# Layer-0 start-up order on VectorE: the one-hot quads of the first two tiles against the neighbour-feature evacuation, with the matching TensorE prologue condition

A Trainium2 kernel in raw Bass, reviewed for correctness before it was run.

## The reference

~~~python
import numpy as np
import jax
import jax.numpy as jnp
def _softmax(x, axis=-1):
    return jax.nn.softmax(x, axis=axis)
def _gelu(x):
    return jax.nn.gelu(x, approximate=True)
def _silu(x):
    return jax.nn.silu(x)
def _sigmoid(x):
    return jax.nn.sigmoid(x)
def _layernorm(x, axis=-1, eps=1e-05):
    m = jnp.mean(x, axis=axis, keepdims=True)
    v = jnp.var(x, axis=axis, keepdims=True)
    return (x - m) / jnp.sqrt(v + eps)
def _scatter_add(tgt, idx, src, axis=0):
    return tgt.at[idx].add(src)
def _segment_sum(src, seg, n):
    return jax.ops.segment_sum(src, seg, n)
kernel_name = 'mk_gnn_preln_d2_gnn_r32_5f2463'
def setup_inputs(seed: int=0):
    np.random.seed(seed)
    _w = jnp.asarray
    def _rec_inputs():
        import jax
        import jax.numpy as jnp
        _gk = jax.random.key(seed)
        x = -0.0003713 + 1 * jax.random.normal(jax.random.fold_in(_gk, 1), (3125, 128), jnp.float32)
        _s = jax.random.randint(jax.random.fold_in(_gk, 2), (50000,), 0, 3125, jnp.int32)
        _d = jax.random.randint(jax.random.fold_in(_gk, 3), (50000,), 0, 3125, jnp.int32)
        _loop = jnp.arange(3125, dtype=jnp.int32)
        src = jnp.concatenate([_s, _d, _loop])
        dst = jnp.concatenate([_d, _s, _loop])
        _o = jnp.argsort(dst, stable=True)
        src = src[_o]
        dst = dst[_o]
        edge_weight = jax.random.uniform(jax.random.fold_in(_gk, 12), (103125,), jnp.float32, 0.0, 0.999999)
        return (x, src, dst, edge_weight)
    x, src, dst, edge_weight = _rec_inputs()
    def _L0_gnn_setup():
        import jax, jax.numpy as jnp
        import numpy as np
        N_NODES = 3125
        TAU = 1.0
        key = jax.random.key(seed)
        ks = jax.random.split(key, 7)
        in_c, out_c = (128, 128)
        E = 50000
        x = jax.random.normal(ks[0], (N_NODES, in_c), dtype=jnp.float32)
        edge_index = jax.random.randint(ks[1], (2, E), 0, N_NODES, dtype=jnp.int64)
        time_diffs = jax.random.uniform(ks[2], (E,), dtype=jnp.float32)
        sc = 1.0 / np.sqrt(in_c)
        W_S_w = jax.random.uniform(ks[3], (out_c, in_c), jnp.float32, -sc, sc)
        W_S_b = jax.random.uniform(ks[4], (out_c,), jnp.float32, -sc, sc)
        W_N_w = jax.random.uniform(ks[5], (out_c, in_c), jnp.float32, -sc, sc)
        W_N_b = jax.random.uniform(ks[6], (out_c,), jnp.float32, -sc, sc)
        return {'x': x, 'edge_index': edge_index, 'time_diffs': time_diffs, 'W_S_w': W_S_w, 'W_S_b': W_S_b, 'W_N_w': W_N_w, 'W_N_b': W_N_b}
    _L0_gnn_all = _L0_gnn_setup()
    _L0_gnn_in = {k: v for k, v in _L0_gnn_all.items() if k in ('W_S_w', 'W_S_b', 'W_N_w', 'W_N_b')}
    del _L0_gnn_all
    def _L1_gnn_setup():
        import jax, jax.numpy as jnp
        import numpy as np
        N, E, D_IN, D_OUT = (3125, 25000, 128, 128)
        key = jax.random.key(seed)
        ks = jax.random.split(key, 11)
        s = 1.0 / np.sqrt(D_IN)
        return {'x': jax.random.normal(ks[0], (N, D_IN), jnp.float32), 'edge_index': jax.random.randint(ks[1], (2, E), 0, N, jnp.int64), 'Wq': jax.random.normal(ks[2], (D_IN, D_OUT), jnp.float32) * s, 'bq': jax.random.normal(ks[3], (D_OUT,), jnp.float32) * 0.01, 'Wk': jax.random.normal(ks[4], (D_IN, D_OUT), jnp.float32) * s, 'bk': jax.random.normal(ks[5], (D_OUT,), jnp.float32) * 0.01, 'Wv': jax.random.normal(ks[6], (D_IN, D_OUT), jnp.float32) * s, 'bv': jax.random.normal(ks[7], (D_OUT,), jnp.float32) * 0.01, 'Ws': jax.random.normal(ks[8], (D_IN, D_OUT), jnp.float32) * s, 'bs': jax.random.normal(ks[9], (D_OUT,), jnp.float32) * 0.01}
    _L1_gnn_all = _L1_gnn_setup()
    _L1_gnn_in = {k: v for k, v in _L1_gnn_all.items() if k in ('Wq', 'bq', 'Wk', 'bk', 'Wv', 'bv', 'Ws', 'bs')}
    del _L1_gnn_all
    return {'x': x, 'src': src, 'dst': dst, 'edge_weight': edge_weight, 'L0_gnn_W_S_w': _L0_gnn_in['W_S_w'], 'L0_gnn_W_S_b': _L0_gnn_in['W_S_b'], 'L0_gnn_W_N_w': _L0_gnn_in['W_N_w'], 'L0_gnn_W_N_b': _L0_gnn_in['W_N_b'], 'L1_gnn_Wq': _L1_gnn_in['Wq'], 'L1_gnn_bq': _L1_gnn_in['bq'], 'L1_gnn_Wk': _L1_gnn_in['Wk'], 'L1_gnn_bk': _L1_gnn_in['bk'], 'L1_gnn_Wv': _L1_gnn_in['Wv'], 'L1_gnn_bv': _L1_gnn_in['bv'], 'L1_gnn_Ws': _L1_gnn_in['Ws'], 'L1_gnn_bs': _L1_gnn_in['bs']}
def reference(x, src, dst, edge_weight, L0_gnn_W_S_w, L0_gnn_W_S_b, L0_gnn_W_N_w, L0_gnn_W_N_b, L1_gnn_Wq, L1_gnn_bq, L1_gnn_Wk, L1_gnn_bk, L1_gnn_Wv, L1_gnn_bv, L1_gnn_Ws, L1_gnn_bs):
    import jax
    import jax.numpy as jnp
    def _L0_gnn_ref(x, edge_index, time_diffs, W_S_w, W_S_b, W_N_w, W_N_b):
        import jax, jax.numpy as jnp
        import numpy as np
        N_NODES = 3125
        TAU = 1.0
        row, col = (edge_index[0], edge_index[1])
        self_features = x @ W_S_w.T + W_S_b
        neighbor_features = x[col] @ W_N_w.T + W_N_b
        time_weights = jnp.exp(-time_diffs / TAU)[:, None]
        weighted = neighbor_features * time_weights
        aggregated = jax.ops.segment_sum(weighted, row, num_segments=N_NODES)
        return jax.nn.relu(self_features + aggregated)
    def _L1_gnn_ref(x, edge_index, Wq, bq, Wk, bk, Wv, bv, Ws, bs):
        import jax, jax.numpy as jnp
        import numpy as np
        N, E, D_IN, D_OUT = (3125, 25000, 128, 128)
        src, dst = (edge_index[0], edge_index[1])
        n = x.shape[0]
        d = Wq.shape[1]
        q = x @ Wq + bq
        k = x @ Wk + bk
        v = x @ Wv + bv
        scale = 1.0 / d ** 0.5
        logits = jnp.sum(q[dst] * k[src], axis=-1) * scale
        m = jax.ops.segment_max(logits, dst, num_segments=n)
        ex = jnp.exp(logits - m[dst])
        denom = jax.ops.segment_sum(ex, dst, num_segments=n)
        alpha = ex / denom[dst]
        agg = jax.ops.segment_sum(alpha[:, None] * v[src], dst, num_segments=n)
        out = agg + x @ Ws + bs
        return jax.nn.elu(out)
    edge_index = jnp.stack([src, dst])
    h = jnp.maximum(_layernorm(x, axis=-1), 0.0)
    x = x + _L0_gnn_ref(h, edge_index, edge_weight, L0_gnn_W_S_w, L0_gnn_W_S_b, L0_gnn_W_N_w, L0_gnn_W_N_b)
    h = jnp.maximum(_layernorm(x, axis=-1), 0.0)
    x = x + _L1_gnn_ref(h, edge_index, L1_gnn_Wq, L1_gnn_bq, L1_gnn_Wk, L1_gnn_bk, L1_gnn_Wv, L1_gnn_bv, L1_gnn_Ws, L1_gnn_bs)
    return x
_drawn_inputs = setup_inputs
def setup_inputs(seed=0):
    import zlib
    import numpy as np
    out = dict(_drawn_inputs(seed))
    spreads = {}
    factors = {'L0_gnn_W_S_b': 6.314,
     'L1_gnn_Wq': 8.0,
     'L1_gnn_bq': 200.0,
     'L1_gnn_Wk': 8.0,
     'L1_gnn_bk': 200.0,
     'L1_gnn_bv': 23.578,
     'L1_gnn_bs': 22.398}
    for name, (base, spread) in spreads.items():
        noise = np.random.default_rng([zlib.crc32(name.encode()), seed]).standard_normal(out[name].shape)
        drawn = base * np.exp(spread * noise) if base else spread * noise
        out[name] = jnp.asarray(drawn.astype(out[name].dtype))
    for name, factor in factors.items():
        out[name] = (out[name] * factor).astype(out[name].dtype)
    return out
~~~

## The kernel before

This version passed the check below.

Parts that the change does not touch are left out, as marked.

~~~python
from contextlib import ExitStack
import numpy as np
import concourse.bass as bass
from concourse import mybir
ALU = mybir.AluOpType
ACT = mybir.ActivationFunctionType
AX = mybir.AxisListType.X
F32 = mybir.dt.float32
BF16 = mybir.dt.bfloat16
I32 = mybir.dt.int32
P = 128
N = 3125
D = 128
E = 103125
NT = -(-N // P)
NP = NT * P
EPS = 1e-5
CHUNK = 256
NCH = -(-E // CHUNK)
EP = NCH * CHUNK
EC = EP // P
PAD_NODE = 1 << 20
TAIL = P
SLOTS = 64
WIN = SLOTS + 1
REC = 8
R_LO, R_HI, R_W = 2, 3, 4
QN = 32
NQ = NP // (2 * QN)
NB = -(-NQ // 4)
NW = 2 * NB
WG = [(0, 4), (4, 6), (10, 6), (16, 6), (22, 4)]
EARLY = 3
KEYS = 2 * NT
KD = NT
GP = 8
NG = QN // GP
FIELDS = 5
F_KEY, F_LO, F_W = 0, 1, 2
assert sum(n for _, n in WG) == NW and all(n % 2 == 0 for _, n in WG)
assert EC * P == EP and NQ % 2 == 0 and GP * KEYS <= 512 and 2 * SLOTS == P
BIG = 2.0 ** 100
SMALL = 2.0 ** 60
PC = [(a, min(4, NT - a)) for a in range(0, NT, 4)]
NPC = len(PC)
SLOTS0 = 2 * NG
assert NPC < SLOTS0 and NPC % 2 == 1 and NT % 2 == 1
HC = 5
NC = NT // HC
CW = HC * P
assert NC * HC == NT
SG = [(0, 7), (7, 6), (13, 6), (19, 6)]
NSG = len(SG)
RING = 4
LOOP_FROM, LOOPS = 3, (NT - 4) // RING
LOOP_TO = LOOP_FROM + LOOPS * RING
STEPS = NT + 3
assert sum(n for _, n in SG) == NT and NSG % 2 == 0 and LOOP_TO < NT
TG = [(a, min(4, NT - a)) for a in range(0, NT, 4)]
FD = 640
NF = NP // FD
FH = FD // 2
def build_gnn(nc, x, dst, dst_next, dst_rows, samples, src, edge_weight, ids, consts, slow_iota,
              ws_t, wn_t, wq, wk, wv, wskip, b_s, b_n, bq, bk, bv, b_skip, out):
    outer = ExitStack()
    with outer:
        def sem(name):
            return outer.enter_context(nc.semaphore(name))
        def sb(stack, name, shape, dt=F32):
            return stack.enter_context(nc.sbuf_tensor(name, shape, dt))
        records = nc.dram_tensor("records", (EP + TAIL, REC), BF16).ap()
        gt = nc.dram_tensor("gt", (NT, P, NT, P), F32).ap()
        wt = nc.dram_tensor("wt", (NT, P, NT, P), F32).ap()
        bank = [outer.enter_context(nc.psum_tensor(f"bank{i}", [P, 2, 512], F32)) for i in range(4)]
# ... lines 75 to 91 left out
        WS_, WN_, WQ_, WK_, WV_, WX_ = range(6)
# ... lines 93 to 100 left out
        s_idx = sem("s_idx")
        s_chunk = [sem(f"s_chunk{g}") for g in range(len(WG))]
        s_over = sem("s_over")
        s_id = sem("s_id")
# ... lines 105 to 109 left out
        s_start = sem("s_start")
        s_win = [sem(f"s_win{g}") for g in range(len(WG))]
        s_xin = sem("s_xin")
        s_bad = sem("s_bad")
# ... lines 114 to 242 left out
        def _(sp):
# ... lines 244 to 263 left out
            sp.wait_ge(s_recst, 32)
            for s, n in ((groups, 2 * NG), (evacs, 4), (st[0], 16), (st[1], 16), (turned, NPC + 1), (l0_ev, 2),
                         (l0_mm, 2), (l0_add, NPC + 2), (masked, 2), (num_ready, RING), (mbc_ready, 1), (sub_done, 2 * NSG),
                         (p_done, RING * NSG), (pre_ready, 2), (out_ready, 2), (out_st[0], 16), (out_st[1], 16),
                         (fs_used, 1), (fs_ev, 4), (fs_free, 1)):
# ... lines 269 to 272 left out
            def load_w(t, v):
                tile = sp.snap(t) if not isinstance(t, int) else t
                sp.wait_ge(turned, NPC * t + 1)
                sp.dma_start(wst[:, v, :, :].rearrange("p h n -> p (h n)"),
                             wt[bass.ds(tile, 1), :, :, :].rearrange("b p h n -> (b p) (h n)")).then_inc(fs_wl[v], 16)
# ... lines 278 to 296 left out
            with sp.Else():
                def store_tile(i, v):
                    tile = sp.snap(i * 2 + v)
                    sp.wait_ge(evacs, 4 + (i * 2 + v + 1) * (4 * NG))
                    sp.dma_start(gt[bass.ds(tile, 1), :, :, :].rearrange("b p h n -> (b p) (h n)"),
                                 gst[:, v, :, :].rearrange("p h n -> p (h n)")).then_inc(st[v], 16)
# ... lines 303 to 309 left out
            def load_g(t, v):
                tile = t if isinstance(t, int) else sp.snap(t)
                sp.wait_ge(p_done, (t + 1) * NSG)
                sp.dma_start(gl_sb[:, v, :], gt[bass.ds(tile, 1), :, :, :].rearrange("b p h n -> (b p) (h n)")).then_inc(gl[v], 16)
# ... lines 314 to 316 left out
            def store_rows(t, u):
                sp.wait_ge(out_ready, 2 + t + 1)
                if isinstance(t, int):
                    rows = min(P, N - t * P)
                    sp.dma_start(out[t * P:t * P + rows, :], res[0:rows, u, :]).then_inc(out_st[u], 16)
                else:
                    sp.dma_start(out[bass.ds(sp.snap(t * P), P), :], res[:, u, :]).then_inc(out_st[u], 16)
            load_g(RING, 0)
# ... lines 325 to 396 left out
        def _(act):
# ... lines 398 to 417 left out
            act.wait_ge(s_ln, 3)
            for n, (a, k) in enumerate(TG):
                for t in range(a, a + k):
                    ins = nc.scalar.activation(kt3[:, t, :], xs[:, t, :], ACT.Relu, bias=nmean[:, t:t + 1],
                                               scale=mean[:, t:t + 1])
                ins.then_inc(s_xn, 1)
            def copy_turned():
                for n, (a, k) in enumerate(TG):
                    act.wait_ge(s_tp, n + 1)
                    nc.scalar.copy(hT[:, a * P:(a + k) * P], ps(n % 2)[:, 0:k * P]).then_inc(s_hT, 1)
# ... lines 428 to 445 left out
            def act_hv(s, w):
                act.wait_ge(s_hnev, len(TG))
                act.wait_ge(l0_mm, NPC * s + 1)
                nc.scalar.copy(hvb[:, w, :], hv[:, bass.ds(s, 1), :].rearrange("p t f -> p (t f)")).then_inc(hvb_ready, 1)
            def act_piece(s, w, j):
                n = PC[j][1] * P
                at = (w + j) % 2
                act.wait_ge(turned, NPC + 1 + NPC * s + j + 1)
                act.wait_ge(l0_mm, NPC * s + j + 1)
                nc.scalar.copy(wsb[:, at, 0:n], ps(4 + at)[:, 0:n]).then_inc(l0_ev, 1)
            with act.If(slow):
# ... lines 457 to 466 left out
                def act_turn(s, w):
                    act_hv(s, w)
                    for j in range(NPC):
                        act_piece(s, w, j)
                with act.Fori(0, NT // 2) as i:
# ... lines 472 to 474 left out
            with act.Else():
                def evacuate(t, v, uses, j):
                    u, g = j // NG, j % NG
                    if j == 0:
                        act.wait_ge(st[v], uses * 16 + 16)
                        act.wait_ge(turned, NPC * t + 1)
                    act.wait_ge(groups, 2 * NG + t * SLOTS0 + j + 1)
                    def place(buf):
                        half = buf[:, v, :, u * 2 * QN:(u + 1) * 2 * QN].rearrange("p h (s n) -> p n s h", s=2)
# ... lines 484 to 487 left out
                    nc.scalar.copy(place(wst), pairs(2 + g % 2)).then_inc(evacs, 1)
                def act_tile(t, v, uses, before):
                    for j in range(SLOTS0):
                        evacuate(t, v, uses, j)
                        if before and j == 0:
                            act_hv(t - 1, 1 - v)
                        if before and j < NPC:
                            act_piece(t - 1, 1 - v, j)
                act_tile(0, 0, 0, False)
                with act.Fori(0, NT // 2) as i:
                    act_tile(i * 2 + 1, 1, i, True)
                    act_tile(i * 2 + 2, 0, i + 1, True)
                act_hv(NT - 1, 0)
                for j in range(NPC):
                    act_piece(NT - 1, 0, j)
            end_stage(act, 2)
# ... lines 504 to 553 left out
        def _(dve):
# ... lines 555 to 559 left out
            V = nc.vector
# ... lines 561 to 619 left out
                dve.wait_ge(s_win[g], 16 * n)
                step(V.tensor_tensor(valid[:, a:a + n, :], win32[:, a:a + n, 0:SLOTS, 0],
                                     nid[:, a:a + n].unsqueeze(2).to_broadcast([P, n, SLOTS]), ALU.is_equal))
                V.tensor_tensor(over[:, a:a + n], win32[:, a:a + n, SLOTS, 0], nid[:, a:a + n], ALU.is_equal).then_inc(s_over, 1)
                blocks = slice(a // 2, (a + n) // 2)
                V.tensor_tensor(xin_field(F_KEY)[:, blocks], win_field(R_HI)[:, blocks],
                                valid[:].rearrange("p (b s) e -> p b s e", s=2)[:, blocks], ALU.mult).then_inc(s_xin, 1)
                for f, cell in ((F_LO, R_LO), (F_W, R_W), (F_W + 1, R_W + 1), (F_W + 2, R_W + 2)):
                    V.tensor_copy(xin_field(f)[:, blocks], win_field(cell)[:, blocks]).then_inc(s_xin, 1)
            for g in range(EARLY):
                open_windows(g)
            for g in range(EARLY, len(WG)):
                open_windows(g)
            dve.wait_ge(s_over, len(WG))
            step(V.tensor_reduce(bad[:, 1:2], over[:], AX, ALU.add))
            V.tensor_reduce(badsum[:], bad[:], AX, ALU.add).then_inc(s_bad, 1)
            dve.wait_ge(s_badsum, 1)
            V.tensor_scalar(flag[:], ps(6)[0:1, 0:1], 1.0, None, ALU.min).then_inc(s_flag, 1)
            dve.wait_ge(s_flag, 1)
            slow = dve.value_load(flag[0:1, 0:1], min_val=0, max_val=1)
            end_stage(dve, 1)
            def neighbours(n):
                a, k = TG[n]
                dve.wait_ge(s_hn, n + 1)
                V.tensor_tensor(hv[:, a:a + k, :], ps(4 + n % 2)[:, 0:k * D].rearrange("p (t f) -> p t f", f=D),
                                brow[:, 0:1, :].to_broadcast([P, k, D]), ALU.add).then_inc(s_hnev, 1)
            def dve_piece(s, w, j):
                a, n = PC[j]
                at = (w + j) % 2
                dve.wait_ge(l0_mm, 2 + NPC * s + j + 1)
                dve.wait_ge(l0_add, NPC * s + j + 3)
                cols = slice(a * P, (a + n) * P)
                V.tensor_tensor(kT[:, cols], kT[:, cols], ps(6 + at)[:, 0:n * P], ALU.add).then_inc(l0_add, 1)
            def tiles(d):
                return slice(d * HC, (d + 1) * HC)
            def rows_in(i):
                return pair(i)[:, 0:CW].rearrange("p (t f) -> p t f", f=D)
            def statistics(d):
                flat = xs[:, tiles(d), :].rearrange("p t f -> p (t f)")
                dve.wait_ge(r_turned, d + 1)
                V.scalar_tensor_tensor(out=flat, in0=pair(0)[:, 0:CW], scalar=0.0, in1=flat, op0=ALU.max,
                                       op1=ALU.add).then_inc(ln_step, 1)
                dve.wait_ge(ln_step, d * 3 + 1)
                for j in range(HC):
                    ins = V.bn_stats(stats[:, j, :], xs[:, d * HC + j, :])
                ins.then_inc(ln_step, 1)
                dve.wait_ge(ln_step, d * 3 + 2)
                for j in range(HC):
                    ins = V.bn_aggr(mv[:, j, :], stats[:, j, :])
                ins.then_inc(ln_step, 1)
            def inverse(d):
                inv, shift = (ln_c[:, d % 2, r, :] for r in range(2))
                dve.wait_ge(ln_std, d + 1)
                V.reciprocal(inv, inv).then_inc(ln_inv, 1)
                dve.wait_ge(ln_inv, d + 1)
                V.scalar_tensor_tensor(out=shift, in0=mv[:, :, 0], scalar=-1.0, in1=inv, op0=ALU.mult,
                                       op1=ALU.mult).then_inc(ln_done, 1)
            def dve_last_tile():
                for j in range(NPC):
                    dve_piece(NT - 1, 0, j)
                    if j == 2:
                        statistics(0)
            with dve.If(slow):
                dve.wait_ge(fs_load, 64)
                V.tensor_copy(f_dst[:], f_i[:, 0, :]).then_inc(fs_cvt, 1)
                V.tensor_copy(f_src[:], f_i[:, 1, :]).then_inc(fs_cvt, 1)
                V.tensor_copy(f_snum[:], f_dnum[:, 0:P]).then_inc(fs_cvt, 1)
                dve.wait_ge(fs_cvt, 3)
                dve.wait_ge(fs_exp, 1)
                def next_numbers(t, by):
                    V.tensor_scalar(t[:], t[:], float(by), None, ALU.add).then_inc(fs_num, 1)
                    dve.wait_ge(fs_num, 1)
                    dve.sem_clear(fs_num)
                with dve.Fori(0, NF):
                    with dve.Fori(0, NT):
                        with dve.Fori(0, EC) as t:
                            dve.wait_ge(fs_used, 1)
                            dve.sem_clear(fs_used)
                            V.tensor_scalar(f_oh[:], f_snum[:], f_src[:, bass.ds(t, 1)], None, ALU.is_equal).then_inc(fs_oh, 1)
                            V.tensor_scalar(f_od[:, 0, :], f_dnum[:], f_dst[:, bass.ds(t, 1)], None,
                                            ALU.is_equal).then_inc(fs_oh, 1)
                            V.tensor_scalar(f_od[:, 1, :], f_dnum[:], f_dst[:, bass.ds(t, 1)], f_w[:, bass.ds(t, 1)],
                                            ALU.is_equal, ALU.mult).then_inc(fs_oh, 1)
                        next_numbers(f_snum, P)
                    next_numbers(f_snum, -NP)
                    next_numbers(f_dnum, FD)
                for n in range(len(TG)):
                    neighbours(n)
                dve.wait_ge(acc_ev, NPC)
                with dve.Fori(0, NT // 2) as i:
                    for w in range(2):
                        for j in range(NPC):
                            dve_piece(i * 2 + w, w, j)
                dve_last_tile()
            with dve.Else():
                def quad(t, u, pieces):
                    q = t * 2 + u
                    dve.wait_ge(groups, (q + 1) * NG)
                    def along(f, n):
                        return xt[:, f:f + 1, bass.ds(q * QN, QN)].to_broadcast([P, n, QN])
                    V.tensor_tensor(oh_key[:, u, 0, :, :], along(F_KEY, KEYS), key_tab[:], ALU.is_equal).then_inc(onehot, 1)
                    V.tensor_tensor(oh_lo[:, u, :, :], along(F_LO, P), lo_tab[:], ALU.is_equal).then_inc(onehot, 1)
                    if pieces:
                        dve_piece(*pieces[0])
                    dve.wait_ge(onehot, t * 8 + u * 4 + 1)
                    for w, n in ((0, KEYS), (1, KD)):
                        V.tensor_tensor(oh_key[:, u, 1 + w, 0:n, :], oh_key[:, u, 0, 0:n, :], along(F_W + w, n),
                                        ALU.mult).then_inc(onehot, 1)
                    for piece in pieces[1:]:
                        dve_piece(*piece)
                def dve_tile(t, v, before, two_before):
                    quad(t, 0, [(t - 2, v, j) for j in range(3, NPC)] if two_before else [])
                    quad(t, 1, [(t - 1, 1 - v, j) for j in range(3)] if before else [])
                dve.wait_ge(s_tab, 2)
                dve_tile(0, 0, False, False)
                for n in range(len(TG)):
                    neighbours(n)
                dve.wait_ge(acc_ev, NPC)
                dve_tile(1, 1, True, False)
                with dve.Fori(1, NT // 2) as i:
                    dve_tile(i * 2, 0, True, True)
                    dve_tile(i * 2 + 1, 1, True, True)
                dve_tile(NT - 1, 0, True, True)
                for j in range(3, NPC):
                    dve_piece(NT - 2, 1, j)
                dve_last_tile()
            end_stage(dve, 2)
            V.tensor_scalar(bcol[:, 3:4], bcol[:, 1:2], float(D) ** -0.5, None, ALU.mult).then_inc(s_qb, 1)
            inverse(0)
            for d in range(NC):
                if d + 1 < NC:
                    statistics(d + 1)
                dve.wait_ge(v_mm, d + 1)
                V.tensor_tensor(vals[:, tiles(d), 0:D], rows_in(3), brow[:, 1:2, :].to_broadcast([P, HC, D]),
                                ALU.add).then_inc(proj_v, 1)
                if d + 1 < NC:
                    inverse(d + 1)
                dve.wait_ge(skip_mm, d + 1)
                V.tensor_tensor(hT3[:, tiles(d), :], rows_in(3), brow[:, 2:3, :].to_broadcast([P, HC, D]),
                                ALU.add).then_inc(proj_v, 1)
            end_stage(dve, 3)
            def mask(t, v, g):
                a, n = SG[g]
                dve.wait_ge(s_ready, t * NSG + g + 1)
                V.tensor_tensor(sm[:, v, a * P:(a + n) * P], score_bank(g)[:, 0:n * P],
                                gl_sb[:, v, a * P:(a + n) * P], ALU.min).then_inc(masked, 1)
            def weigh(t, v, g):
                a, n = SG[g]
                dve.wait_ge(exp_done, t * NSG + g + 1)
                part = sm[:, v, a * P:(a + n) * P]
                V.scalar_tensor_tensor(out=part, in0=gl_sb[:, v, a * P:(a + n) * P], scalar=0.0, in1=part,
                                       op0=ALU.max, op1=ALU.mult).then_inc(p_done, 1)
            def dve_step(t, v, turn):
                now, before, two, three = live(t), live(t - 1), live(t - 2), live(t - 3)
                v2, u3 = (v - 2) % RING, (v - 3) % 2
                if now:
                    dve.wait_ge(gl[v], turn * 16 + 16)
                    dve.wait_ge(num_ready, t + 1)
                    mask(t, v, 0)
                if before:
                    dve.wait_ge(mt_ready, t)
                    V.tensor_reduce(mcol[:], ps(6)[:, 0:P], AX, ALU.max).then_inc(m_ready, 1)
                if two:
                    weigh(t - 2, v2, 0)
                if before:
                    dve.wait_ge(m_ready, t)
                    V.tensor_scalar(diag[:], ident[:], mcol[:, 0:1], None, ALU.mult).then_inc(dg_ready, 1)
                if three:
                    dve.wait_ge(num_ready, RING + t - 2)
                    V.tensor_scalar(rden[:, u3, :], ps(4 + u3)[:, D:D + 1], 1.0, None, ALU.max).then_inc(rd_ready, 1)
                if now:
                    mask(t, v, 1)
                if three:
                    dve.wait_ge(rd_ready, 2 * (t - 3) + 1)
                    V.reciprocal(rden[:, u3, :], rden[:, u3, :]).then_inc(rd_ready, 1)
                if two:
                    weigh(t - 2, v2, 1)
                if now:
                    mask(t, v, 2)
                if three:
                    dve.wait_ge(rd_ready, 2 * (t - 3) + 2)
                    dve.wait_ge(out_ready, t - 3 + 1)
                    V.scalar_tensor_tensor(out=pre[:, u3, :], in0=ps(4 + u3)[:, 0:D], scalar=rden[:, u3, :],
                                           in1=hT[:, bass.ds((t - 3) * P, P)], op0=ALU.mult,
                                           op1=ALU.add).then_inc(pre_ready, 1)
                if two:
                    weigh(t - 2, v2, 2)
                if now:
                    mask(t, v, 3)
                if two:
                    weigh(t - 2, v2, 3)
                if now:
                    dve.wait_ge(masked, 2 + (t + 1) * NSG)
                    V.tensor_reduce(mx[:], sm[:, v, :].rearrange("p (h d) -> p d h", d=P), AX, ALU.max).then_inc(mx_ready, 1)
            for t in range(LOOP_FROM):
                dve_step(t, t % RING, 0)
            with dve.Fori(0, LOOPS) as i:
                for k in range(RING):
                    dve_step(i * RING + LOOP_FROM + k, (LOOP_FROM + k) % RING, i + (LOOP_FROM + k) // RING)
            for t in range(LOOP_TO, STEPS):
                dve_step(t, t % RING, t // RING)
        @block.tensor
        def _(pe):
            T = nc.tensor
            pe.wait_ge(s_id, 2)
            for n, (a, k) in enumerate(TG):
                pe.wait_ge(s_xn, n + 1)
                if n >= 2:
                    pe.wait_ge(s_hT, n - 1)
                for j in range(k):
                    ins = T.transpose(ps(n % 2)[:, j * P:(j + 1) * P], kt3[:, a + j, :], ident[:])
                ins.then_inc(s_tp, 1)
            def turn_windows(g):
                a, n = WG[g]
                pe.wait_ge(s_xin, (g + 1) * FIELDS)
                for b in range(a // 2, (a + n) // 2):
                    if b >= 2:
                        pe.wait_ge(s_xtev, b - 1)
                    for f in range(FIELDS):
                        ins = T.transpose(ps(4 + b % 2).bitcast(BF16)[:, f * P:(f + 1) * P], xin[:, b, f, :], ident_b[:])
                    ins.then_inc(s_xt, 1)
            for g in range(EARLY):
                turn_windows(g)
            pe.wait_ge(s_wts, 16 * 12)
            for g in range(EARLY, len(WG)):
                turn_windows(g)
            pe.wait_ge(s_bad, 1)
            pe.wait_ge(s_init, 5)
            T.matmul(ps(6)[0:1, 0:1], badsum[:], ones[:, 0:1], start=True, stop=True).then_inc(s_badsum, 1)
            pe.wait_ge(s_flag, 1)
            slow = pe.value_load(flag[0:1, 0:1], min_val=0, max_val=1)
            end_stage(pe, 1)
            for j, (a, k) in enumerate(PC):
                if j >= 2:
                    pe.wait_ge(acc_ev, j - 1)
                T.matmul(ps(6 + j % 2)[:, 0:k * P], wts[:, WS_, :], hT[:, a * P:(a + k) * P], start=True,
                         stop=True).then_inc(acc_mm, 1)
            def neighbours_mm(n):
                a, k = TG[n]
                if n >= 2:
                    pe.wait_ge(s_hnev, n - 1)
                for j in range(k):
                    ins = T.matmul(ps(4 + n % 2)[:, j * D:(j + 1) * D], hT[:, (a + j) * P:(a + j + 1) * P], wts[:, WN_, :],
                                   start=True, stop=True)
                ins.then_inc(s_hn, 1)
            neighbours_mm(0)
            neighbours_mm(1)
            def pe_turn(s, w, j):
                a, n = PC[j]
                at = (w + j) % 2
                pe.wait_ge(l0_ev, NPC * s + j + 1)
                for h in range(n):
                    ins = T.transpose(ps(4 + at)[:, h * P:(h + 1) * P], wst[:, w, a + h, :], ident[:])
                ins.then_inc(turned, 1)
            def pe_product(s, w, j):
                n = PC[j][1] * P
                at = (w + j) % 2
                if j == 0:
                    pe.wait_ge(hvb_ready, s + 1)
                pe.wait_ge(l0_ev, 2 + NPC * s + j + 1)
                pe.wait_ge(l0_add, NPC + NPC * s + j + 1)
                T.matmul(ps(6 + at)[:, 0:n], hvb[:, w, :], wsb[:, at, 0:n], start=True, stop=True).then_inc(l0_mm, 1)
            def turn_sums(d):
                if d >= 1:
                    pe.wait_ge(ln_step, d * 3 - 2)
                for j in range(HC):
                    a = (d * HC + j) * P
                    ins = T.transpose(pair(0)[:, j * P:(j + 1) * P], kT[:, a:a + P], ident[:])
                ins.then_inc(r_turned, 1)
            def pe_last(j):
                if j == 4:
                    pe.wait_ge(l0_add, NPC + 2 + NPC * (NT - 1) + 2)
                    turn_sums(0)
            with pe.If(slow):
                def edge_column(first, tiles_before=None):
                    pe.wait_ge(fs_oh, 3)
                    pe.sem_clear(fs_oh)
                    if first:
                        pe.wait_ge(fs_ev, tiles_before * 4 + 4)
                    for k in range(2):
                        for a in range(2):
                            ins = T.matmul(ps(2 * k + a)[:, 0:FH], f_oh[:], f_od[:, k, a * FH:(a + 1) * FH], start=first,
                                           stop=False, skip_group_check=True)
                    ins.then_inc(fs_used, 1)
                with pe.Fori(0, NF) as c:
                    with pe.Fori(0, NT) as h:
                        edge_column(True, c * NT + h)
                        with pe.Fori(1, EC):
                            edge_column(False)
                        pe.drain().then_inc(fs_mm, 1)
                def pe_tile_slow(s, w, uses, last=False):
                    pe.wait_ge(fs_wl[w], uses * 16 + 16)
                    for j in range(NPC + 1):
                        if j < NPC:
                            pe_turn(s, w, j)
                        if j >= 1:
                            pe_product(s, w, j - 1)
                        if last:
                            pe_last(j)
                for n in range(2, len(TG)):
                    neighbours_mm(n)
                pe.wait_ge(acc_ev, NPC)
                with pe.Fori(0, NT // 2) as i:
                    pe_tile_slow(i * 2, 0, i)
                    pe_tile_slow(i * 2 + 1, 1, i)
                pe_tile_slow(NT - 1, 0, NT // 2, last=True)
            with pe.Else():
                def pe_group(t, j):
                    u, g = j // NG, j % NG
                    if g == 0:
                        pe.wait_ge(onehot, t * 8 + 4 + 4 * u)
                        pe.wait_ge(pool_part, t * 4 + 2 + 2 * u)
                    pe.wait_ge(evacs, (t * SLOTS0 + j) * 2 + 2)
                    for n in range(GP):
                        p = g * GP + n
                        lo = oh_lo[:, u, :, p]
                        for w in range(3):
                            T.matmul(ps(2 + g % 2)[:, n * KEYS:(n + 1) * KEYS], lo, oh_key[:, u, 1 + w, :, p],
                                     start=w == 0, stop=w == 2)
                        ins = T.matmul(ps(g % 2)[:, n * KEYS:(n + 1) * KEYS], lo, oh_key[:, u, 0, :, p],
                                       start=True, stop=True)
                    ins.then_inc(groups, 1)
                def pe_layer0(s, w, j):
                    if j == 0:
                        pe.wait_ge(evacs, 4 + (s + 1) * 2 * SLOTS0)
                    if j < NPC:
                        pe_turn(s, w, j)
                    if j >= 1:
                        pe_product(s, w, j - 1)
                def pe_tile(t, v):
                    for j in range(SLOTS0):
                        pe_group(t, j)
                        pe_layer0(t - 1, 1 - v, j)
                for j in range(SLOTS0):
                    pe_group(0, j)
                    if 2 <= j - 2 < len(TG):
                        neighbours_mm(j - 2)
                neighbours_mm(len(TG) - 1)
                pe.wait_ge(acc_ev, NPC)
                with pe.Fori(0, NT // 2) as i:
                    pe_tile(i * 2 + 1, 1)
                    pe_tile(i * 2 + 2, 0)
                for j in range(SLOTS0):
                    pe_layer0(NT - 1, 0, j)
                    pe_last(j)
            end_stage(pe, 2)
            def across(i, w, done):
                for a, n in ((0, 4 * P), (4 * P, CW - 4 * P)):
                    ins = T.matmul(pair(i)[:, a:a + n], wts[:, w, :], hc[:, a:a + n], start=True, stop=True)
                ins.then_inc(done, 1)
            def down(i, w, done):
                for j in range(HC):
                    ins = T.matmul(pair(i)[:, j * D:(j + 1) * D], hc[:, j * P:(j + 1) * P], wts[:, w, :], start=True, stop=True)
                ins.then_inc(done, 1)
            for d in range(NC):
                if d + 1 < NC:
                    turn_sums(d + 1)
                pe.wait_ge(xn_ready, d + 1)
                for j in range(HC):
                    ins = T.transpose(pair(1)[:, j * P:(j + 1) * P], xn[:, d % 2, j, :], ident[:])
                ins.then_inc(xn_turned, 1)
                pe.wait_ge(hc_ready, d + 1)
                if d >= 1:
                    pe.wait_ge(proj_a, d * 2)
                    pe.wait_ge(proj_v, d * 2)
                across(2, WK_, k_mm)
                down(3, WV_, v_mm)
                pe.wait_ge(proj_a, d * 2 + 1)
                across(2, WQ_, q_mm)
                pe.wait_ge(proj_v, d * 2 + 1)
                down(3, WX_, skip_mm)
            end_stage(pe, 3)
            def scores(t, g):
                a, n = SG[g]
                pe.wait_ge(masked, t * NSG + g + 1)
                for j in range(n):
                    ins = T.matmul(score_bank(g)[:, j * P:(j + 1) * P], kT[:, (a + j) * P:(a + j + 1) * P],
                                   qT[:, bass.ds(t * P, P)], start=True, stop=True)
                ins.then_inc(s_ready, 1)
            def values(t, v, g):
                a, n = SG[g]
                pe.wait_ge(p_done, RING * NSG + t * NSG + g + 1)
                if g == 0:
                    pe.wait_ge(pre_ready, t + 1)
                for h in range(a, a + n):
                    ins = T.matmul(ps(4 + v % 2)[:, 0:D + 1], sm[:, v, h * P:(h + 1) * P], vals[:, h, :], start=h == 0,
                                   stop=h == NT - 1)
                if g == NSG - 1:
                    ins.then_inc(num_ready, 1)
            def pe_step(t, v):
                now, before, two = live(t), live(t - 1), live(t - 2)
                following = live(t + 1)
                if before:
                    pe.wait_ge(mx_ready, t)
                    T.transpose(ps(6)[:, 0:P], mx[:], ident[:]).then_inc(mt_ready, 1)
                if now:
                    scores(t, 2)
                if two:
                    values(t - 2, (v - 2) % RING, 0)
                if before:
                    pe.wait_ge(dg_ready, t)
                    pe.wait_ge(mbc_ready, t)
                    T.matmul(ps(7)[:, 0:P], ones[:], diag[:], start=True, stop=True).then_inc(mb_ready, 1)
                if now:
                    scores(t, 3)
                if two:
                    values(t - 2, (v - 2) % RING, 1)
                if following:
                    scores(t + 1, 0)
                if two:
                    values(t - 2, (v - 2) % RING, 2)
                if following:
                    scores(t + 1, 1)
                if two:
                    values(t - 2, (v - 2) % RING, 3)
            scores(0, 0)
            scores(0, 1)
            for t in range(LOOP_FROM):
                pe_step(t, t % RING)
            with pe.Fori(0, LOOPS) as i:
                for k in range(RING):
                    pe_step(i * RING + LOOP_FROM + k, (LOOP_FROM + k) % RING)
            for t in range(LOOP_TO, STEPS):
                pe_step(t, t % RING)
def _layout(a, pad, value):
    return np.concatenate([a, np.full((pad,) + a.shape[1:], value, a.dtype)])
def kernel(x, src, dst, edge_weight, L0_gnn_W_S_w, L0_gnn_W_S_b, L0_gnn_W_N_w, L0_gnn_W_N_b, L1_gnn_Wq, L1_gnn_bq,
           L1_gnn_Wk, L1_gnn_bk, L1_gnn_Wv, L1_gnn_bv, L1_gnn_Ws, L1_gnn_bs):
    import concourse.bacc as bacc
    from concourse.bass_utils import run_bass_kernel_spmd
    dst_p = _layout(np.asarray(dst), EP - E + 1, PAD_NODE)
    r = np.arange(P)
    ids = np.stack([4 * 2 * QN * (k // 2) + 2 * QN * (r // QN) + QN * (k % 2) + r % QN for k in range(NW)], 1)
    keys = np.where((r[:, None] >= SLOTS) == (np.arange(KEYS)[None] >= NT), np.arange(KEYS)[None] % NT + 1, -1)
    consts = np.concatenate([np.broadcast_to(r, (P, P)), np.eye(P), keys], 1)
    arrays = {
        "x": np.asarray(x),
        "dst": dst_p[:EP],
        "dst_next": dst_p[1:EP + 1],
        "dst_rows": dst_p[:EP].reshape(NCH, CHUNK),
        "samples": dst_p[:EP:CHUNK][None, :],
        "src": _layout(np.asarray(src), EP - E, 0),
        "edge_weight": _layout(np.asarray(edge_weight), EP - E, 0),
        "ids": ids.astype(np.float32),
        "consts": consts.astype(np.float32),
        "slow_iota": np.broadcast_to(np.arange(FD), (P, FD)).astype(np.float32),
# ... lines 1066 to 1073 left out
    arrays = {k: np.ascontiguousarray(v) for k, v in arrays.items()}
    nc = bacc.Bacc("TRN2", target_bir_lowering=False, num_devices=1)
    args = {k: nc.dram_tensor(f"in_{k}", v.shape, mybir.dt.from_np(v.dtype), kind="ExternalInput").ap()
            for k, v in arrays.items()}
    out = nc.dram_tensor("out_0", (N, D), F32, kind="ExternalOutput").ap()
# ... lines 1079 to 1082 left out
~~~

## The change

The change builds the one-hot tables of tile 1's first quad before VectorE starts to evacuate the neighbour projections, so that TensorE finds the operands of `pe_group(1, 0)` ready when it leaves the prologue. The first two tiles are written out as explicit `quad` calls, so `dve_tile` loses its `before` and `two_before` flags and serves only the steady state. On TensorE the prologue condition is rewritten as `j >= NG`, which shows its link to the number of groups per quad.

~~~diff
--- before.py
+++ after.py
@@ -726,21 +726,23 @@
                         V.tensor_tensor(oh_key[:, u, 1 + w, 0:n, :], oh_key[:, u, 0, 0:n, :], along(F_W + w, n),
                                         ALU.mult).then_inc(onehot, 1)
                     for piece in pieces[1:]:
                         dve_piece(*piece)
-                def dve_tile(t, v, before, two_before):
-                    quad(t, 0, [(t - 2, v, j) for j in range(3, NPC)] if two_before else [])
-                    quad(t, 1, [(t - 1, 1 - v, j) for j in range(3)] if before else [])
+                def dve_tile(t, v):
+                    quad(t, 0, [(t - 2, v, j) for j in range(3, NPC)])
+                    quad(t, 1, [(t - 1, 1 - v, j) for j in range(3)])
                 dve.wait_ge(s_tab, 2)
-                dve_tile(0, 0, False, False)
+                quad(0, 0, [])
+                quad(0, 1, [])
+                quad(1, 0, [])
                 for n in range(len(TG)):
                     neighbours(n)
                 dve.wait_ge(acc_ev, NPC)
-                dve_tile(1, 1, True, False)
+                quad(1, 1, [(0, 0, j) for j in range(3)])
                 with dve.Fori(1, NT // 2) as i:
-                    dve_tile(i * 2, 0, True, True)
-                    dve_tile(i * 2 + 1, 1, True, True)
-                dve_tile(NT - 1, 0, True, True)
+                    dve_tile(i * 2, 0)
+                    dve_tile(i * 2 + 1, 1)
+                dve_tile(NT - 1, 0)
                 for j in range(3, NPC):
                     dve_piece(NT - 2, 1, j)
                 dve_last_tile()
             end_stage(dve, 2)
@@ -951,9 +953,9 @@
                         pe_group(t, j)
                         pe_layer0(t - 1, 1 - v, j)
                 for j in range(SLOTS0):
                     pe_group(0, j)
-                    if 2 <= j - 2 < len(TG):
+                    if j >= NG:
                         neighbours_mm(j - 2)
                 neighbours_mm(len(TG) - 1)
                 pe.wait_ge(acc_ev, NPC)
                 with pe.Fori(0, NT // 2) as i:
~~~

## The check

The check is the build for the chip, then a run in the instruction-level simulator with its race detector on. The run must end, and the outputs must be finite and agree with the reference within bounds. The ways it can end:

A. it passes
B. a data race: two accesses to the same memory (SBUF, PSUM or DRAM) that nothing orders, a PSUM bank conflict among them
C. a semaphore race: a wait that different increments can meet, or an increment or clear that is not ordered with a wait and can change what the wait sees
D. deadlock or hang: instructions wait on each other for ever, whether the build finds the cycle, the simulator stops, or the run times out
E. NaN or inf turns up in an output or on the way
F. wrong values: finite, but they differ from the reference by more than the check allows
G. a read of memory that was never written or still holds another tile's data, or an access out of bounds
H. the build refuses the kernel: no space, an operand or instruction that the hardware rules do not allow, or a check of the builder such as low-precision accumulation
I. the chip stops the program with an error

## The review, before the run

Constants: NT = 25, NG = 4, SLOTS0 = 8, NPC = len(TG) = 7. `groups` starts at 8, `evacs` at 4, `l0_ev` at 2 and `turned` at 8.

**TensorE condition.** `2 <= j - 2 < len(TG)` with j in 0..7 selects j = 4..7. `j >= NG` selects the same, so the TensorE program is unchanged.

**Pieces.** The old `dve_tile(1, 1, True, False)` gave `quad(1, 0, [])` and `quad(1, 1, [(0, 0, j)…])`. The new calls pass the same arguments. The loop and the last tile keep both piece lists. Safe.

**Deadlock.** `quad(1, 0)` has q = 2 and waits for `groups` ≥ 12, which is `pe_group(0, 0..3)`.
- Those groups need `onehot` ≥ 4 from `quad(0, 0)`, Pool's part, and `evacs` up to 8 from ACT's slots 0 and 1.
- The first TensorE wait on `s_hnev` is in `neighbours_mm(2)`, after `pe_group(0, 4)`. That group needs `onehot` ≥ 8, already given by `quad(0, 1)`.
- ACT's `act_tile(0, 0, 0, False)` does not wait on `s_hnev`. No cycle.

**One-hot buffers.** `quad(1, 0)` overwrites the u = 0 half. `groups` ≥ 12 proves that its four readers finished, while `pe_group(0, 4..7)` reads u = 1. Safe.

**Semaphore counts.** `onehot` still rises by 4 per quad, in the same order and from one engine. `s_hn` and `s_hnev` are unchanged.

**PSUM ps(4) and ps(5): the place of least trust.** `neighbours_mm(n)` writes `ps(4 + n % 2)` and VectorE's `neighbours(n)` reads it. Layer 0 then reuses both banks: `pe_turn` transposes into `ps(4 + at)`. The last reads are n = 5 in ps(5) and n = 6 in ps(4). The first new writes are `pe_turn(0, 0, 0)` into ps(4) and `pe_turn(0, 0, 1)` into ps(5).

TensorE's waits before `pe_turn(0, 0, 0)` are these:
- `neighbours_mm(6)` waits for `s_hnev` ≥ 5, which covers n = 0..4 only.
- `acc_ev` ≥ 7 comes from ACT ahead of its tile-0 evacuations. It cannot depend on the late neighbours, since those evacuations are needed to reach them.
- `pe_group(1, 0)` waits for `onehot` ≥ 12, `pool_part` ≥ 6 and `evacs` ≥ 18.
- `pe_layer0(0, 0, 0)` waits for `evacs` ≥ 20, met by ACT's tile 0 alone (4 + 16).
- `pe.wait_ge(l0_ev, NPC * s + j + 1)` asks for 1, and the initial value is 2.

Before the change, `onehot` reached 12 only in `quad(1, 0)`, which followed all seven `neighbours`. That wait therefore also proved ps(4) and ps(5) drained. Now `quad(1, 0)` runs first, `onehot` reaches 12 earlier, and the proof is gone.

No other wait replaces it. ACT's `act.wait_ge(s_hnev, len(TG))` sits in `act_hv`, which reaches TensorE through `hvb_ready` in `pe_product(0, 0, 0)`. That comes after both `pe_turn(0, 0, 0)` and `pe_turn(0, 0, 1)`. `pe_group(1, 1)` between them waits only for `evacs` ≥ 20 in addition.

So VectorE's read of ps(4)[:, 0:128] in `neighbours(6)` and TensorE's transposes into ps(4)[:, 0:512] are unordered, and ps(5) is in the same state against `neighbours(5)`. The Trainium skill's PSUM page says that a TensorE write meeting a VectorE read in one bank and quadrant raises a collision error and can return wrong data.

In time, the 32 matmuls of `pe_group(1, 0)` and ACT's backlog probably let `neighbours(6)` finish first. The values may well come out right, but a detector that goes by ordering should still report the pair.

**Others.** `xt` for q = 2 is complete before the stage-1 barrier, as for q = 0. `hv` is consumed only through `act_hv`, which has its wait. `kT` pieces still follow `acc_ev` ≥ 7. No arithmetic, shape or dtype changes.

Chances: A 11, B 82, C 2, D 2, E 0, F 1, G 1, H 0, I 1.

Forecast: B

## The result

The version failed with a data race.

~~~text
PsumBankConflict: PSUM bank conflict (core 0): PE WRITE(bank2) and the earlier DVE READ(bank2) both use PSUM bank 4, partitions 0-31, and nothing orders them: the earlier instruction is DVE instruction #147 and engine PE is only synchronized with DVE instructions through #145. Two engines may not access one 2048-byte PSUM bank within the same 32-partition quadrant at the same time, reads included and whether or not their bytes overlap (here partitions 0-127 on DVE and 0-127 on PE): the bank is one single-ported RAM per partition and the hardware does not arbitrate. On trn2 the NEFF runs to completion and NRT reports TRAINIUM_NC_ERROR_TYPE_PSUM_COLLISION (NRT_EXEC_COMPLETED_WITH_ERR, code 1004), a colliding read can return corrupted data and a colliding Activation or DVE write is mostly dropped; measured for every pairing of a PE write, an Activation read or write and a DVE read or write in one block, clean across quadrants and across banks. Order the two with a semaphore wait, or put them on different banks. (neuron-cc's scheduler fences such pairs, in a pass concourse does not run; Tile serializes the accesses to each PSUM bank.)
Prior Instruction I-2163 : DVE TensorTensor wait:S[s_hn]>=7 out=[dt.float32@hv_set+3072:[[3200, 128], [1, 128]]] in=[dt.float32@bank2_set:[[1024, 128], [1, 128]], dt.float32@brow_set:[[384, 128], [1, 128]]] op=AluOpType.add  update:S[s_hnev]++1
Current Instruction I-3864 :  PE Matmult wait:S[l0_ev]>=R[PE_tmp_3861] out=[dt.float32@bank2_set:[[1024, 128], [1, 128]]] in=[dt.float32@ident_set:[[128, 128], [1, 128]], dt.float32@wst_set:[[6400, 128], [1, 128]]] start_tensor_calc=True stop_tensor_calc=True is_transpose=True tile_size=(128, 128) tile_position=(0, 0) 
~~~

## The repair

A later version passed the same check. Against the failing version:

~~~diff
--- before.py
+++ after.py
@@ -915,18 +915,19 @@
                         if j < NPC:
                             pe_turn(s, w, j)
                         if j >= 1:
                             pe_product(s, w, j - 1)
                         if last:
                             pe_last(j)
                 for n in range(2, len(TG)):
                     neighbours_mm(n)
                 pe.wait_ge(acc_ev, NPC)
+                pe.wait_ge(s_hnev, len(TG))
                 with pe.Fori(0, NT // 2) as i:
                     pe_tile_slow(i * 2, 0, i)
                     pe_tile_slow(i * 2 + 1, 1, i)
                 pe_tile_slow(NT - 1, 0, NT // 2, last=True)
             with pe.Else():
                 def pe_group(t, j):
                     u, g = j // NG, j % NG
                     if g == 0:
                         pe.wait_ge(onehot, t * 8 + 4 + 4 * u)
@@ -952,18 +953,19 @@
                     for j in range(SLOTS0):
                         pe_group(t, j)
                         pe_layer0(t - 1, 1 - v, j)
                 for j in range(SLOTS0):
                     pe_group(0, j)
                     if j >= NG:
                         neighbours_mm(j - 2)
                 neighbours_mm(len(TG) - 1)
                 pe.wait_ge(acc_ev, NPC)
+                pe.wait_ge(s_hnev, len(TG))
                 with pe.Fori(0, NT // 2) as i:
                     pe_tile(i * 2 + 1, 1)
                     pe_tile(i * 2 + 2, 0)
                 for j in range(SLOTS0):
                     pe_layer0(NT - 1, 0, j)
                     pe_last(j)
             end_stage(pe, 2)
             def across(i, w, done):
                 for a, n in ((0, 4 * P), (4 * P, CW - 4 * P)):
~~~

## Which parts matter

Each of these was run through the same check:

- only the part of the repair at lines 924 to 924 (from `with pe.Fori(0, NT // 2) as i:`) of the failing version: failed with a data race, as before
- only the part of the repair at lines 961 to 961 (from `with pe.Fori(0, NT // 2) as i:`) of the failing version: passed the check

## Why

**The fault.** The PSUM bank behind `ps(4)` is used by different engines in turn. VectorE's `neighbours(n)` reads `ps(4 + n % 2)`, and TensorE's `pe_turn` later transposes into `ps(4 + at)`. The change moved `quad(1, 0, [])` ahead of the loop `for n in range(len(TG)): neighbours(n)`. That move removed the only order between the last of those reads and the first of those transposes.

**How the old order worked.** Each quad raises `onehot` by 4, so it stands at 4, 8 and 12 after `quad(0, 0)`, `quad(0, 1)` and `quad(1, 0)`. For t = 1, g = 0 and u = 0, `pe.wait_ge(onehot, t * 8 + 4 + 4 * u)` asks for 12. In the old version the increments from 9 to 12 came after all seven `neighbours` on VectorE. The wait was written for the one-hot operands, but it also proved that `ps(4)` and `ps(5)` had been read out.

After the change, `onehot` reaches 12 before `neighbours(0)`. The wait then says nothing about those reads.

**What is left.** TensorE's own wait on these reads is `pe.wait_ge(s_hnev, n - 1)`, which in `neighbours_mm(6)` asks for 5 and covers n = 0 to 4. The remaining waits before `pe_turn(0, 0, 0)` add nothing:
- `evacs` ≥ 20 is met by ACT's tile 0, since 4 + 16 = 20.
- `l0_ev` ≥ 1 is met by its initial 2.
- `act_hv`, which does wait for `s_hnev` = 7, reaches TensorE first through `hvb_ready` in `pe_product(0, 0, 0)`, after the transposes.

**The message.** The VectorE instruction waits for `s_hn` ≥ 7 and writes `hv_set+3072`. Since 6 · 4 · 128 = 3072, it is `neighbours(6)`, instruction #147. "Only synchronized with DVE instructions through #145" fits `neighbours(4)`, two instructions earlier, which is the 5 in the wait. The TensorE instruction is a transpose from the start of `wst` to the start of `bank2`, so w = 0, j = 0 and h = 0. In the first trip of the loop, `pe_tile(1, 1)` calls `pe_layer0(0, 0, 0)`, which issues it. Later trips follow a `pe_product` that has waited for `hvb_ready`.

**The repair.** `pe.wait_ge(s_hnev, len(TG))` in front of the fast branch's loop is what counts. Alone (line 961) it passed. It is a cure, because the seventh increment is attached to `neighbours(6)` itself, so TensorE cannot transpose into either bank until that read has completed. It cannot close a cycle: the TensorE work that `neighbours(6)` needs stands earlier in code order.

The same wait in the slow branch (line 924) has nothing to do with this failure. Alone, it failed as before.

**Not settled.** `neighbours(5)` against `pe_turn(0, 0, 1)` on `ps(5)` is open by the same reading, but the tool reported only the first pair. The printed lines of the slow branch show no wait for `s_hnev` = 7 before its first `pe_turn` either. Some lines there are left out, and no run shown tells whether that branch was unordered.

## On a chip

It could do harm: the Trainium skill's page "PSUM — Partial Sum Buffer" says that a TensorE write that meets a VectorE read in one bank and quadrant ends the run with a collision error and mostly gives the reader wrong data. That requires the two to overlap in time. The 32 matmuls of `pe_group(1, 0)` stand between `neighbours_mm(6)` and the transpose, and no chip run shown tells whether the overlap occurs.

## The review in hindsight

The forecast was right, and it named the pair that the tool reported: `neighbours(6)` on `ps(4)` against the first `pe_turn`. The deciding step was to ask what the `onehot` wait had proved besides its own operands: "Now `quad(1, 0)` runs first, `onehot` reaches 12 earlier, and the proof is gone." Listing every other TensorE wait with its number, `s_hnev` ≥ 5 above all, then closed the ways out. The tool's "#145" against #147 agrees with that count.

One gap remains. The review traced only the fast branch. `pe_tile_slow` also calls `pe_turn(0, 0, 0)` after `neighbours_mm(6)`, with only `acc_ev`, `fs_wl` and `l0_ev` printed in between. The full repair adds the same wait there, although the check did not need it.

## What to carry to other kernels

When instructions of one engine are reordered, list every wait on another engine that is met by the moved increments, and ask what else each wait proved through program order. Here a wait for one-hot tables had also been the proof that two PSUM banks were drained. Let the engine that reuses a bank wait on the semaphore that the last reader raises, with the full count: 5 of 7 left the last two reads open.
